# A change to a kernel

A Trainium2 kernel in raw Bass. Each change is traced through the code before it is run; then its result is given, and at the end why.

## The inputs

From the reference program:

~~~python
kernel_name = 'mk_flamingo_gated_d1_seqx_r4_fb8cf6'
~~~

The reference program's inputs, by name, type and shape:

~~~text
x: float32 [16, 256, 512]
ctx_2048: float32 [16, 256, 512]
g_xattn: float32 [1]
g_ffn: float32 [1]
L0_xattn_ssm_kernel: float32 [32, 512]
L0_xattn_D: float32 [32]
L0_ffn_conv_w: float32 [512, 2]
L0_ffn_Wq: float32 [512, 256]
L0_ffn_Wk: float32 [512, 256]
L0_ffn_Wv: float32 [512, 512]
L0_ffn_Wg: float32 [512, 512]
L0_ffn_router_w: float32 [16, 32, 2]
L0_ffn_Wout: float32 [512, 512]
~~~

## The kernel

This version passes the check below. Parts that the changes do not touch are left out, as marked.

~~~python
from contextlib import ExitStack
import numpy as np
import concourse.bass as bass
from concourse import mybir
ALU = mybir.AluOpType
ACT = mybir.ActivationFunctionType
F32 = mybir.dt.float32
F32R = mybir.dt.float32r
AX_X = mybir.AxisListType.X
P = 128
EPS = 1e-5
C_ID, C_MASK, C_RANK, C_COS, C_SIN, C_COLS = 0, 128, 256, 384, 400, 416
def view(ap, dims):
    return bass.AP(tensor=ap.tensor, offset=ap.offset, ap=[ap.ap[0]] + dims)
def can_wait(value):
    return not isinstance(value, int) or value > 0
def flamingo_gated_layer(nc, x, ctx_t, g_xattn, g_ffn, ssm_kernel, ssm_D, conv_w, Wq, Wk, Wv, Wg,
                         router_w, Wout, consts, out):
    NB, ROWS, L = x.shape
    HD = NB // 2
    NH = ROWS // HD
    CH = L // P
    RH, HDV, RATIO = router_w.shape
    DK = Wq.shape[1]
    HDK = DK // RH
    DV = Wv.shape[1]
    NROT = HD // 2
    PAIRS = RH // 2
    FULL = NROT * HD * NB
    HALF = HD // 2 * NB
    EXT = (HD + NROT) * NB
    ROW = HD * NB
    K0, LOG0 = DK, 2 * DK
    V0 = LOG0 + RH
    G0 = V0 + DV
    PROJ = G0 + DV
    xg = x.rearrange("b (h j) l -> h j b l", j=HD)
    og = out.rearrange("b (h j) l -> h j b l", j=HD)
    taps_dram = nc.dram_tensor("taps_dram", (NH, 2, P + L), F32, kind="Internal")
    with ExitStack() as stack:
        def sb(name, *free):
            return stack.enter_context(nc.sbuf_tensor(name, [P, *free], F32))
        def parts(name, *free):
            return [stack.enter_context(nc.sbuf_tensor(f"{name}_{k}", [P, *free], F32R)) for k in ("high", "low")]
        def setup_sb(name, *free):
            return setup.enter_context(nc.sbuf_tensor(name, [P, *free], F32))
        def sem(name):
            return stack.enter_context(nc.semaphore(name))
        const = sb("const", C_COLS)
        w_all_p = parts("w_all", CH, PROJ)
        w_out_p = parts("w_out", CH, L)
# ... lines 52 to 54 left out
        w_mean = sb("w_mean", CH, RH)
# ... lines 56 to 69 left out
        toep = stack.enter_context(nc.sbuf_tensor("toep", [P, 2, 2, L], F32R))
        z_terms = sb("z_terms", CH, 8 * ROW)
        x2 = sb("x2", 4, L)
# ... lines 73 to 90 left out
        setup = ExitStack()
        w_all = setup_sb("w_all", CH, PROJ)
        w_out = setup_sb("w_out", CH, L)
        w_tmp = z_terms[:, :, 0:DV]
        router = setup_sb("router", RH * HDV, RATIO)
        router_d = setup_sb("router_d", RH * HDV)
        taps = setup_sb("taps", P + L)
        taps_p = setup.enter_context(nc.sbuf_tensor("taps_p", [P, 2, P + L], F32R))
        setup.close()
        y_raw = sb("y_raw", CH, P)
        qk_sb = sb("qk_sb", 2 * RH, HDK)
        rot_a = sb("rot_a", 2 * RH, HDK)
        rot_b = sb("rot_b", 2 * RH, HDK)
        v_sb = sb("v_sb", DV)
        gate_sb = sb("gate_sb", DV)
        qke = sb("qke", 2 * RH, RATIO * HDK)
        qeT = sb("qeT", CH, P)
        keT = sb("keT", CH, P)
        att = sb("att", CH, CH, P)
        o_sq = sb("o_sq", RH, HDV)
        oT = sb("oT", CH, P)
        gated = sb("gated", DV)
        out_sb = sb("out_sb", 2, L)
        yT_p = parts("yT", CH, P)
        gatedT_p = parts("gatedT", CH, P)
        bank = [stack.enter_context(nc.psum_tensor(f"bank{i}", [P, 512], F32)) for i in range(8)]
        ident = const[:, C_ID:C_ID + P]
        mask = const[:, C_MASK:C_MASK + P]
        rank = const[:, C_RANK:C_RANK + P]
        s_taps_in, s_taps_out, s_consts, s_gates, s_wv, s_weights, s_wout = (
            sem(n) for n in ("s_taps_in", "s_taps_out", "s_consts", "s_gates", "s_wv", "s_weights", "s_wout"))
        s_x = [sem(f"s_x{i}") for i in range(2)]
        s_kx = [sem(f"s_kx{i}") for i in range(2)]
        s_toep = [sem(f"s_toep{i}") for i in range(2)]
        s_stored = [sem(f"s_stored{i}") for i in range(2)]
        taps_zero, taps_high, taps_ready, gates_ready, wout_ready = (
            sem("taps_zero"), sem("taps_high"), sem("taps_ready"), sem("gates_ready"), sem("wout_ready"))
        w_step, w_centred, w_high, w_ready, half_ready = (
            sem("w_step"), sem("w_centred"), sem("w_high"), sem("w_ready"), sem("half_ready"))
        conv_last_ps = sem("conv_last_ps")
        gatedT_ps, zT_ps, out_ps, logit_ps, q_ps, v_ps, g_ps, cnt_ps = (
            sem(n) for n in ("gatedT_ps", "zT_ps", "out_ps", "logit_ps", "q_ps", "v_ps", "g_ps", "cnt_ps"))
# ... lines 133 to 156 left out
        FIRST, LAST = -2, NH
        def run(eng, step):
            def peeled(h):
                step(h // 2, h % 2, h % 4, 0 <= h - 1, 0 <= h < NH, 0 <= h + 1 < NH, h + 2 < NH)
            for h in range(FIRST, LAST + 1):
                peeled(h)
        SCORE_BANKS = (2, 4, 5, 3)
        PASSES = ((0, 0), (0, 1), (1, 0))
        block = stack.enter_context(nc.Block())
        @block.sync
        def _(eng):
            eng.dma_start(taps[0:NH, P:P + L], ssm_kernel).then_inc(s_taps_in, 16)
            eng.dma_start(d_tap[0:NH, :], ssm_D.rearrange("(h a) -> h a", a=1)).then_inc(s_taps_in, 16)
            eng.dma_start(kx[:, 0, :, :], ctx_t[0]).then_inc(s_kx[0], 16)
            eng.dma_start(const[:, :], consts).then_inc(s_consts, 16)
            eng.dma_start(x_in[:, 0, :], xg[0]).then_inc(s_x[0], 16)
            eng.dma_start(kx[:, 1, :, :], ctx_t[1]).then_inc(s_kx[1], 16)
            eng.wait_ge(taps_ready, 2)
            eng.dma_start(taps_dram.ap(), taps_p[0:NH, :, :].bitcast(F32)).then_inc(s_taps_out, 16)
            eng.wait_ge(s_taps_out, 16)
            def toeplitz(p, h):
                src = taps_dram.ap()[h, 0, :]
                src = bass.AP(tensor=src.tensor, offset=src.offset + 1, ap=[[1, P], [P + L, 2], [1, L]])
                eng.dma_start(toep[:, p, :, :].bitcast(F32), src).then_inc(s_toep[p], 16)
# ... lines 181 to 202 left out
        def _(eng):
            def transpose4(dst, src, last):
                for c in range(CH):
                    ins = nc.tensor.transpose(dst[:, c * P:(c + 1) * P], src(c), ident)
                ins.then_inc(last, 1)
            def add_transposed(h1):
                for c in range(CH):
                    if c == 0:
                        eng.wait_ge(mul_last, h1 + 1)
                    eng.wait_ge(mul_done[c], h1 + 1)
                    for i in range(2 * NROT):
                        ins = nc.tensor.matmul(bank[2][:, c * P:(c + 1) * P], z_terms[:, c, i * ROW:(i + 1) * ROW], ident,
                                               is_transpose=True, start=(c == 0 and i == 0), stop=(i == 2 * NROT - 1),
                                               skip_group_check=True)
                ins.then_inc(xo_ps, 1)
            def conv(p, lc, h1):
                for mc in range(lc + 1):
                    if lc == mc:
                        eng.wait_ge(kv_ready[mc], h1 + 1)
                    for i, (a, b) in enumerate(PASSES):
                        ins = nc.tensor.matmul(bank[lc % 2][:, :], toep[:, 1 - p, a, (lc - mc) * P:(lc - mc + 1) * P],
                                               kv_p[b][:, 1 - p, mc, 0:FULL],
                                               start=(mc == 0 and i == 0), stop=(mc == lc and i == len(PASSES) - 1))
                        if mc == lc and i == len(PASSES) - 1:
                            ins.then_inc(conv_ps[lc], 1)
            def conv_last(p, h1):
                eng.wait_ge(kv_ready[CH - 1], h1 + 1)
                for diag in range(CH):
                    for i, (a, b) in enumerate(PASSES):
                        ins = nc.tensor.matmul(bank[2][:, diag * HALF:CH * HALF], toep[:, 1 - p, a, diag * P:(diag + 1) * P],
                                               kv_p[b][:, 1 - p, 0:CH - diag, FULL:FULL + HALF],
                                               start=(diag == 0 and i == 0), stop=(diag == CH - 1 and i == len(PASSES) - 1),
                                               skip_group_check=True)
                ins.then_inc(conv_last_ps, 1)
            def project(dst, src_p, w_p, c0, cols, done, low_ready, value, passes=range(len(PASSES))):
                for i in passes:
                    a, b = PASSES[i]
                    if a == 1:
                        eng.wait_ge(low_ready, value)
                    for c in range(CH):
                        ins = nc.tensor.matmul(dst[:, 0:cols], src_p[a][:, c, :], w_p[b][:, c, c0:c0 + cols],
                                               start=(i == 0 and c == 0), stop=(i == len(PASSES) - 1 and c == CH - 1))
                        if i == len(PASSES) - 1 and c == CH - 1:
                            ins.then_inc(done, 1)
            eng.wait_ge(s_consts, 16)
            def step(t, p, q, tail, back, front, pre):
                h = 2 * t + p
                def attention_output():
                    for r in range(CH):
                        eng.wait_ge(mask_done[r], h)
                    eng.wait_ge(v_copied, h)
                    for c in range(CH):
                        for r in range(CH):
                            i = CH * c + r
                            ins = nc.tensor.matmul(bank[4][r * HDV:(r + 1) * HDV, c * P:(c + 1) * P],
                                                   v_sb[:, i * HDV:(i + 1) * HDV], att[:, r, c, :], start=True, stop=True)
                    ins.then_inc(oT_ps, 1)
                def scores():
                    eng.wait_ge(keT_sb, h + 1)
# ... lines 262 to 265 left out
                    for c in range(CH):
                        for r in range(CH):
# ... lines 268 to 270 left out
                            if c == CH - 1:
                                ins.then_inc(attn_ps[r], 1)
                if back:
                    eng.wait_ge(z_ready, h + 1)
# ... lines 275 to 293 left out
                if front:
                    if can_wait(h):
                        eng.wait_ge(mask_done[0], h)
                    elif can_wait(h + 1):
                        eng.wait_ge(x2_ready, h + 1)
                    conv_last(p, h + 1)
                if back:
                    if isinstance(h, int) and h == 0:
                        eng.wait_ge(w_ready, CH)
                    eng.wait_ge(y_high, h + 1)
                    if can_wait(h):
                        eng.wait_ge(mask_done[3], h)
# ... lines 306 to 323 left out
                if back:
                    if can_wait(h):
                        eng.wait_ge(o_normed, h)
                    project(bank[4], yT_p, w_all_p, V0, DV, v_ps, y_low, h + 1)
                if front:
                    if pre:
                        eng.wait_ge(qx_ready, h + 3)
# ... lines 331 to 336 left out
                if back:
                    if can_wait(h):
                        eng.wait_ge(mask_done[2], h)
                    project(bank[5], yT_p, w_all_p, G0, DV, g_ps, y_low, h + 1)
                    eng.wait_ge(qke_ready, h + 1)
                    eng.wait_ge(gate_ready, h + 1)
                    transpose4(bank[5], lambda c: qke[:, RH + 4 * c:RH + 4 * c + 4, :], keT_ps)
                    transpose4(bank[3], lambda c: qke[:, 4 * c:4 * c + 4, :], qeT_ps)
                if tail:
                    if isinstance(h, int) and h == 1:
                        eng.wait_ge(w_ready, CH + 1)
                    eng.wait_ge(gatedT_high, h)
                    if back:
                        eng.wait_ge(ratio_ready, h + 1)
# ... lines 351 to 357 left out
        def _(eng):
            eng.dma_start(gates[:, 0:1], g_xattn.rearrange("(a n) -> a n", a=1).partition_broadcast(P)
                          ).then_inc(s_gates, 16)
            eng.dma_start(gates[:, 1:2], g_ffn.rearrange("(a n) -> a n", a=1).partition_broadcast(P)
                          ).then_inc(s_gates, 16)
            eng.dma_start(w_conv[:, :, :], conv_w.rearrange("(c p) k -> p c k", p=P)).then_inc(s_gates, 16)
            eng.dma_start(router[:, :, :], router_w.rearrange("h v r -> (h v) r").partition_broadcast(P)
                          ).then_inc(s_wv, 16)
            eng.dma_start(w_all[:, :, V0:V0 + DV], Wv.rearrange("(c p) n -> p c n", p=P)).then_inc(s_wv, 16)
            def weights_high(c):
                if c == 0:
                    eng.wait_ge(s_weights, 48)
                    eng.wait_ge(w_centred, 1)
                eng.activation(w_all_p[0][:, c, :], w_all[:, c, :], ACT.Copy).then_inc(w_high, 1)
            def output_weights_high():
                eng.wait_ge(s_wout, 16)
                eng.wait_ge(gates_ready, 1)
                eng.activation(w_out[:, :, :], w_out[:, :, :], ACT.Copy, scale=gates[:, 1:2]).then_inc(wout_ready, 1)
                eng.wait_ge(wout_ready, 1)
                eng.activation(w_out_p[0][:, :, :], w_out[:, :, :], ACT.Copy).then_inc(w_high, 1)
            def extend(dst, src, done):
                psum = src[:, :].rearrange("p (c n) -> p c n", c=CH)
                eng.activation(dst[:, :, 0:ROW], psum, ACT.Copy)
                eng.activation(dst[:, :, ROW:EXT], psum[:, :, 0:EXT - ROW], ACT.Copy).then_inc(done, 1)
            eng.wait_ge(taps_zero, 2)
            eng.activation(taps_p[0:NH, 0, :], taps[0:NH, :], ACT.Copy).then_inc(taps_high, 1)
            def kv_round(p, c, h2):
                eng.wait_ge(kv_made[c], h2 + 1)
                if can_wait(h2 - 1):
                    eng.wait_ge(conv_ps[CH - 1], h2 - 1)
                    eng.wait_ge(conv_last_ps, h2 - 1)
                eng.activation(kv_p[0][:, p, c, :], kv[:, c % 2, :], ACT.Copy).then_inc(kv_high[c], 1)
            def step(t, p, q, tail, back, front, pre):
                h = 2 * t + p
                first_step = isinstance(h, int) and h == -2
                setup_step = isinstance(h, int) and h == -1
                if setup_step:
                    weights_high(0)
                if back:
                    eng.wait_ge(zT_ps, h + 1)
                    if can_wait(h):
                        eng.wait_ge(y_low, h)
                    elif isinstance(h, int):
                        eng.wait_ge(w_ready, CH)
                    for c in range(CH):
                        ins = eng.activation(y_raw[:, c, :], bank[7][:, c * P:(c + 1) * P], ACT.Copy,
                                             scale=w_conv[:, c, 1:2])
                    ins.then_inc(y_cur, 1)
                if pre:
                    kv_round(p, 0, h + 2)
# ... lines 408 to 415 left out
                if first_step:
                    eng.wait_ge(s_gates, 48)
                    eng.activation(gates[:, :], gates[:, :], ACT.Tanh).then_inc(gates_ready, 1)
                if setup_step:
                    weights_high(1)
                    weights_high(2)
                if back:
                    eng.wait_ge(y_conv, h + 1)
                    if can_wait(h):
                        eng.wait_ge(g_ps, h)
                    eng.activation(yT_p[0][:, :, :], y_raw[:, :, :], ACT.Silu).then_inc(y_high, 1)
                    eng.wait_ge(y_high, h + 1)
                    eng.activation(y_raw[:, :, :], y_raw[:, :, :], ACT.Silu).then_inc(y_ready, 1)
# ... lines 429 to 431 left out
                        eng.wait_ge(o_summed, h - 1)
                    eng.activation(o_sq[:, :, :], bank[4][:, :].rearrange("p (a n) -> p a n", n=HDV), ACT.Square
                                   ).then_inc(o_squared, 1)
                if isinstance(h, int) and h == 0:
                    output_weights_high()
                if first_step:
                    for w, c0, cols in ((Wq, 0, DK), (Wk, K0, DK), (Wg, G0, DV)):
                        eng.dma_start(w_all[:, :, c0:c0 + cols], w.rearrange("(c p) n -> p c n", p=P)
                                      ).then_inc(s_weights, 16)
                    eng.dma_start(w_out[:, :, :], Wout.rearrange("(c p) n -> p c n", p=P)).then_inc(s_wout, 16)
                if setup_step:
                    weights_high(3)
                if back:
                    eng.wait_ge(q_ps, h + 1)
                    if can_wait(h):
# ... lines 447 to 450 left out
                    eng.activation(qk_sb[:, RH:2 * RH, :], bank[6][:, 0:DK].rearrange("p (a n) -> p a n", n=HDK),
                                   ACT.Copy).then_inc(qk_copied, 1)
                    if can_wait(h):
                        eng.wait_ge(rth1_ready, h)
                    eng.activation(ad[:, :], bank[6][:, DK:DK + RH], ACT.Abs).then_inc(ad_ready, 1)
                    eng.wait_ge(ad_ready, h + 1)
                    eng.activation(th[:, :], ad[:, :], ACT.Tanh, scale=0.5).then_inc(th_ready, 1)
                    eng.wait_ge(th_ready, h + 1)
                    eng.activation(th1[:, :], th[:, :], ACT.Copy, bias=1.0).then_inc(th1_ready, 1)
                if pre:
                    eng.wait_ge(rstd1_ready, h + 3)
                    eng.activation(nmr1[:, :], nmu1[:, :], ACT.Copy, scale=rstd1[:, 0:1]).then_inc(nmr1_ready, 1)
                    if can_wait(h + 2):
                        eng.wait_ge(qT_ps, h + 2)
# ... lines 465 to 472 left out
                if back:
                    eng.wait_ge(v_ps, h + 1)
                    if can_wait(h):
                        eng.wait_ge(oT_ps, h)
                    eng.activation(v_sb[:, :], bank[4][:, :], ACT.Copy).then_inc(v_copied, 1)
                if pre:
                    kv_round(p, 2, h + 2)
                    kv_round(p, 3, h + 2)
# ... lines 481 to 486 left out
                if back:
                    eng.wait_ge(g_ps, h + 1)
                    if can_wait(h):
                        eng.wait_ge(gated_ready, h)
                    eng.activation(gate_sb[:, :], bank[5][:, :], ACT.Silu).then_inc(gate_ready, 1)
                if front:
                    eng.wait_ge(rstd2_ready, h + 2)
                    eng.activation(nmr2[:, :], nmu2[:, :], ACT.Copy, scale=rstd2[:, 0:1]).then_inc(nmr2_ready, 1)
                    if can_wait(h + 1):
                        eng.wait_ge(zT_ps, h + 1)
# ... lines 497 to 511 left out
        def _(eng):
            eng.memset(minus_half[:, :], -0.5).then_inc(half_ready, 1)
            eng.wait_ge(half_ready, 1)
            eng.wait_ge(s_consts, 16)
            def products(t, p, c, h2):
                if c == 0:
                    eng.wait_ge(s_kx[p], 16 * (t + 2))
                if c >= 2:
                    eng.wait_ge(kv_ready[c - 2], h2 + 1)
                elif can_wait(h2):
                    eng.wait_ge(kv_ready[c + 2], h2)
                eng.tensor_tensor(view(kv[:, c % 2, 0:FULL], [[ROW, NROT], [1, ROW]]),
                                  view(kx[:, p, c, 0:ROW], [[0, NROT], [1, ROW]]),
                                  view(kx[:, p, c, 0:ROW], [[NB, NROT], [1, ROW]]), ALU.mult)
                eng.tensor_tensor(kv[:, c % 2, FULL:FULL + HALF], kx[:, p, c, 0:HALF],
                                  kx[:, p, c, HALF:2 * HALF], ALU.mult).then_inc(kv_made[c], 1)
            def kv_rest(p, c, h2):
                eng.wait_ge(kv_high[c], h2 + 1)
                eng.tensor_tensor(kv_p[1][:, p, c, :], kv[:, c % 2, :], kv_p[0][:, p, c, :].bitcast(F32), ALU.subtract
                                  ).then_inc(kv_ready[c], 1)
            def rsqrt(dst, src, n, ready, value, done):
                eng.wait_ge(ready, value)
                eng.tensor_tensor(dst[:, 0:n], src[:, 0:n], minus_half[:, 0:n], ALU.pow).then_inc(done, 1)
            def step(t, p, q, tail, back, front, pre):
                h = 2 * t + p
# ... lines 537 to 545 left out
                if back:
# ... lines 547 to 549 left out
                    eng.tensor_tensor(rot_a[:, :, :], qk_sb[:, :, :], view(const[:, C_COS:C_COS + 1], [[0, 2 * RH], [1, HDK]]),
                                      ALU.mult).then_inc(rot_prod, 1)
                    hf = HDK // 2
                    for a in range(2):
                        s = const[:, C_SIN + a * hf:C_SIN + a * hf + 1]
                        eng.tensor_tensor(rot_b[:, :, a * hf:(a + 1) * hf], qk_sb[:, :, (1 - a) * hf:(2 - a) * hf],
                                          view(s, [[0, 2 * RH], [1, hf]]), ALU.mult).then_inc(rot_prod, 1)
                    eng.wait_ge(rot_prod, 3 * h + 3)
                    eng.tensor_tensor(rot_a[:, :, :], rot_a[:, :, :], rot_b[:, :, :], ALU.add).then_inc(rot_ready, 1)
                if pre:
                    products(t, p, 2, h + 2)
# ... lines 561 to 567 left out
        def _(eng):
            eng.memset(taps[0:NH, 0:P], 0.0).then_inc(taps_zero, 1)
            eng.wait_ge(s_taps_in, 32)
            eng.tensor_tensor(taps[0:NH, P:P + 1], taps[0:NH, P:P + 1], d_tap[0:NH, :], ALU.add).then_inc(taps_zero, 1)
            eng.memset(u[:, :], 0.0).then_inc(taps_ready, 1)
            eng.wait_ge(taps_high, 1)
            eng.tensor_tensor(taps_p[0:NH, 1, :], taps[0:NH, :], taps_p[0:NH, 0, :].bitcast(F32), ALU.subtract
                              ).then_inc(taps_ready, 1)
            def prepare_weights():
                wv = w_all[:, :, V0:V0 + DV]
                eng.wait_ge(s_wv, 32)
                eng.tensor_tensor(router_d[:, :], router[:, :, 1], router[:, :, 0], ALU.subtract).then_inc(w_step, 1)
                eng.wait_ge(w_step, 1)
                eng.tensor_tensor(w_tmp, wv, view(router_d[:, 0:1], [[0, CH], [1, DV]]), ALU.mult
                                  ).then_inc(w_step, 1)
                eng.wait_ge(w_step, 2)
                for c in range(CH):
                    eng.tensor_reduce(w_all[:, c, LOG0:LOG0 + RH],
                                  w_tmp[:, c, :].rearrange("p (h v) -> p h v", v=HDV), AX_X, ALU.add
                                      ).then_inc(w_step, 1)
                for c in range(CH):
                    eng.tensor_reduce(w_mean[:, c, :], wv[:, c, :].rearrange("p (h v) -> p h v", v=HDV), AX_X, ALU.add
                                      ).then_inc(w_step, 1)
                eng.wait_ge(w_step, 2 + 2 * CH)
                eng.tensor_scalar(w_mean[:, :, :], w_mean[:, :, :], 1.0 / HDV, None, ALU.mult).then_inc(w_step, 1)
                eng.wait_ge(w_step, 3 + 2 * CH)
                for c in range(CH):
                    per_head = wv[:, c, :].rearrange("p (h v) -> p h v", v=HDV)
                    ins = eng.tensor_tensor(per_head, per_head, view(w_mean[:, c, 0:1], [[1, RH], [0, HDV]]), ALU.subtract)
                ins.then_inc(w_centred, 1)
            def weights_low(c):
                eng.wait_ge(w_high, c + 1)
                eng.tensor_tensor(w_all_p[1][:, c, :], w_all[:, c, :], w_all_p[0][:, c, :].bitcast(F32), ALU.subtract
                                  ).then_inc(w_ready, 1)
            def output_weights_low():
                eng.wait_ge(w_high, CH + 1)
                eng.tensor_tensor(w_out_p[1][:, :, :], w_out[:, :, :], w_out_p[0][:, :, :].bitcast(F32), ALU.subtract
                                  ).then_inc(w_ready, 1)
            def multiply(p, lc, h1):
                eng.wait_ge(conv_ps[lc], h1 + 1)
                if lc == 0:
                    eng.wait_ge(qx_ready, h1 + 1)
                    if can_wait(h1):
                        eng.wait_ge(xo_ps, h1)
                q = qx[:, 1 - p, lc, 0:1]
                y = bank[lc % 2]
                eng.tensor_tensor(view(z_terms[:, lc, 0:1], [[ROW, NROT], [1, ROW]]),
                                  view(y[:, 0:1], [[ROW, NROT], [1, ROW]]),
                                  view(q, [[NB, NROT], [1, ROW]]), ALU.mult)
                first = 4 * ROW + NB
                eng.tensor_tensor(view(z_terms[:, lc, first:first + 1], [[ROW + NB, NROT - 1], [1, ROW]]),
                                  view(y[:, ROW:ROW + 1], [[ROW, NROT - 1], [1, ROW]]),
                                  view(q, [[0, NROT - 1], [1, ROW]]), ALU.mult).then_inc(mul_done[lc], 1)
            def mask_scores(r):
                eng.tensor_tensor(att[:, r, :, :], bank[SCORE_BANKS[r]][:, :].rearrange("p (c n) -> p c n", c=CH),
                                  view(mask[:, 0:1], [[0, CH], [1, P]]), ALU.mult).then_inc(mask_done[r], 1)
            def expand():
                eng.tensor_tensor(view(qke[:, 0, 0:1], [[RATIO * HDK, 2 * RH], [HDK, RATIO], [1, HDK]]),
                                  view(rot_a[:, 0, 0:1], [[HDK, 2 * RH], [0, RATIO], [1, HDK]]),
                                  view(sel[:, 0, 0, 0:1], [[RATIO, 2 * RH], [1, RATIO], [0, HDK]]),
                                  ALU.mult).then_inc(qke_ready, 1)
            def multiply_last(p, h1):
                eng.wait_ge(conv_last_ps, h1 + 1)
                y = view(bank[2][:, 0:1], [[HALF, CH], [NB, 4], [1, NB]])
                q = qx[:, 1 - p, 0, :]
                a, b = 4 * ROW, 7 * ROW + HALF
                eng.tensor_tensor(view(z_terms[:, 0, a:a + 1], [[8 * ROW, CH], [ROW + NB, 4], [1, NB]]), y,
                                  view(q[:, HALF:HALF + 1], [[EXT, CH], [NB, 4], [1, NB]]), ALU.mult)
                eng.tensor_tensor(view(z_terms[:, 0, b:b + 1], [[8 * ROW, CH], [NB, 4], [1, NB]]), y,
                                  view(q[:, 0:1], [[EXT, CH], [NB, 4], [1, NB]]), ALU.mult).then_inc(mul_last, 1)
            def step(t, p, q, tail, back, front, pre):
                h = 2 * t + p
# ... lines 640 to 642 left out
                if back:
                    eng.wait_ge(y_cur, h + 1)
                    for c in range(CH):
                        cur = y_raw[:, c, :].rearrange("p (j l) -> p j l", l=NB)[:, :, 1:NB]
                        prev = bank[7][:, c * P:(c + 1) * P].rearrange("p (j l) -> p j l", l=NB)[:, :, 0:NB - 1]
                        ins = eng.scalar_tensor_tensor(out=cur, in0=prev, scalar=w_conv[:, c, 0:1], in1=cur,
                                                       op0=ALU.mult, op1=ALU.add)
                    ins.then_inc(y_conv, 1)
                if front:
                    multiply(p, 1, h + 1)
                if setup_step:
                    weights_low(1)
                if back:
                    eng.wait_ge(y_high, h + 1)
                    eng.wait_ge(y_ready, h + 1)
                    eng.tensor_tensor(yT_p[1][:, :, :], y_raw[:, :, :], yT_p[0][:, :, :].bitcast(F32), ALU.subtract
                                      ).then_inc(y_low, 1)
                if pre:
                    eng.wait_ge(s_x[p], 16 * (t + 2))
                    eng.bn_stats(stats1[:, :], x_in[:, p, :]).then_inc(bn1_done, 1)
                    eng.wait_ge(bn1_done, h + 3)
# ... lines 664 to 668 left out
                    eng.tensor_scalar(nmu1[:, :], mv1[:, 0:1], -1.0, None, ALU.mult)
                    eng.tensor_scalar(ve1[:, :], mv1[:, 1:2], EPS, None, ALU.add).then_inc(ve1_ready, 1)
                if front:
                    multiply(p, 2, h + 1)
                if tail:
                    eng.wait_ge(o_squared, h)
                    eng.tensor_reduce(o_var[:, :], o_sq[:, :, :], AX_X, ALU.add).then_inc(o_summed, 1)
                    eng.wait_ge(o_summed, h)
                    eng.wait_ge(eps_ready, h)
                    eng.scalar_tensor_tensor(out=o_ve[:, :], in0=o_var[:, :], scalar=1.0 / HDV, in1=eps_w[:, :],
                                             op0=ALU.mult, op1=ALU.add).then_inc(o_ve_ready, 1)
                if front:
                    multiply_last(p, h + 1)
                if back:
# ... lines 683 to 688 left out
                    eng.tensor_scalar(sel[:, :, :, 1], d, 0.0, None, ALU.is_gt)
                    eng.tensor_scalar(u[:, :], bank[6][:, DK:DK + RH], 0.0, 0.5, ALU.is_gt, ALU.subtract).then_inc(u_ready, 1)
                if setup_step:
                    weights_low(2)
                if isinstance(h, int) and h == 0:
                    output_weights_low()
                if isinstance(h, int) and h == -2:
                    prepare_weights()
                    weights_low(0)
                if tail:
                    eng.wait_ge(o_rstd_ready, h)
                    if can_wait(h - 1):
                        eng.wait_ge(gatedT_ps, h - 1)
                    eng.tensor_tensor(gated[:, :].rearrange("p (a n) -> p a n", n=HDV),
                                      bank[4][:, :].rearrange("p (a n) -> p a n", n=HDV),
                                      view(o_rstd[:, 0:1], [[1, RH], [0, HDV]]), ALU.mult).then_inc(o_normed, 1)
                    eng.wait_ge(o_normed, h)
                    eng.wait_ge(gate_ready, h)
                    eng.tensor_tensor(gated[:, :], gated[:, :], gate_sb[:, :], ALU.mult).then_inc(gated_ready, 1)
                if back:
                    eng.wait_ge(th1_ready, h + 1)
# ... lines 710 to 712 left out
                if back:
                    eng.wait_ge(cnt_ps, h + 1)
                    eng.wait_ge(rth1_ready, h + 1)
                    eng.tensor_tensor(ratio[:, :], rth1[:, :], bank[6][:, 0:RH], ALU.mult).then_inc(ratio_ready, 1)
                    eng.wait_ge(ratio_ready, h + 1)
                    eng.scalar_tensor_tensor(out=eps_w[:, :], in0=ratio[:, :], scalar=4 * EPS, in1=ratio[:, :],
                                             op0=ALU.mult, op1=ALU.mult).then_inc(eps_ready, 1)
                    eng.wait_ge(rot_ready, h + 1)
                    if can_wait(h):
                        eng.wait_ge(keT_ps, h)
                        eng.wait_ge(qeT_ps, h)
                    expand()
                if front:
                    eng.wait_ge(xo_ps, h + 2)
                    if isinstance(h, int) and h == -1:
                        eng.wait_ge(gates_ready, 1)
                    eng.scalar_tensor_tensor(out=x2[:, (q + 1) % 4, :], in0=bank[2][:, :], scalar=gates[:, 0:1],
                                             in1=x_in[:, 1 - p, :], op0=ALU.mult, op1=ALU.add).then_inc(x2_ready, 1)
                    eng.wait_ge(x2_ready, h + 2)
                    eng.bn_stats(stats2[:, :], x2[:, (q + 1) % 4, :]).then_inc(bn2_done, 1)
                    eng.wait_ge(bn2_done, h + 2)
                    eng.memset(held[:, :], 0.0)
# ... lines 735 to 738 left out
                    eng.tensor_scalar(nmu2[:, :], mv2[:, 0:1], -1.0, None, ALU.mult)
                    eng.tensor_scalar(ve2[:, :], mv2[:, 1:2], EPS, None, ALU.add).then_inc(ve2_ready, 1)
                if tail:
                    eng.wait_ge(gatedT_high, h)
                    eng.tensor_tensor(gatedT_p[1][:, :, :], bank[7][:, :].rearrange("p (c n) -> p c n", c=CH),
                                      gatedT_p[0][:, :, :].bitcast(F32), ALU.subtract).then_inc(gatedT_ready, 1)
                if setup_step:
                    weights_low(3)
                if isinstance(h, int) and h == 0:
                    eng.wait_ge(w_ready, CH + 1)
                if tail:
                    eng.wait_ge(out_ps, h)
                    if not isinstance(h, int) or h >= 3:
# ... lines 752 to 754 left out
                if back:
                    for r in range(CH):
                        eng.wait_ge(attn_ps[r], h + 1)
                        if r == 0 and can_wait(h):
                            eng.wait_ge(oT_ps, h)
                        mask_scores(r)
            run(eng, step)
def shape_constants(NB, HDK):
    p = np.arange(P)
    pos = p % NB
    same = (p[:, None] // NB == p[None, :] // NB) & (pos[:, None] <= pos[None, :])
    inv = (np.float32(1.0) / np.float32(10000.0) ** (np.arange(0, HDK, 2, dtype=np.float32) / np.float32(HDK)))
    f = pos[:, None].astype(np.float32) * inv[None, :].astype(np.float32)
    cos, sin = np.cos(f), np.sin(f)
    rank = same + np.diag(pos + 1.0)
    parts = [np.eye(P), same * HDK ** -0.5, rank, cos, cos, -sin, sin]
    return np.concatenate([a.astype(np.float32) for a in parts], axis=1)
_NAMES = ["x", "ctx_2048", "g_xattn", "g_ffn", "L0_xattn_ssm_kernel", "L0_xattn_D", "L0_ffn_conv_w", "L0_ffn_Wq",
          "L0_ffn_Wk", "L0_ffn_Wv", "L0_ffn_Wg", "L0_ffn_router_w", "L0_ffn_Wout"]
def context_columns(ctx, HD, NH):
    NB, ROWS, L = ctx.shape
    a = ctx.reshape(NB, NH, HD, L // P, P)[..., ::-1].transpose(1, 4, 3, 2, 0)
    a = np.concatenate([a, a[:, :, :, :HD // 2]], axis=3)
    return np.ascontiguousarray(a.reshape(NH, P, L // P, (HD + HD // 2) * NB))
def kernel(**inputs):
# ... lines 780 to 783 left out
    for name in _NAMES:
# ... lines 785 to 789 left out
        args.append(nc.dram_tensor(f"in_{name}", a.shape, mybir.dt.from_np(a.dtype), kind="ExternalInput").ap())
    c = shape_constants(inputs["x"].shape[0], inputs["L0_ffn_Wq"].shape[1] // inputs["L0_ffn_router_w"].shape[0])
    arrays["shape_consts"] = c
    args.append(nc.dram_tensor("shape_consts", c.shape, F32, kind="ExternalInput").ap())
    args.append(nc.dram_tensor("out_x", inputs["x"].shape, F32, kind="ExternalOutput").ap())
# ... lines 795 to 798 left out
~~~

## The check

Each version is built for the chip and then run in the instruction-level simulator with its race detector on. The run must end, and the outputs must be finite and agree with the reference within bounds. A version can fail by a data race, a semaphore race, a deadlock, NaN or inf, wrong values, a read of memory that it has not written, or a refusal by the build. The simulator fills memory that was never written with NaN and refuses most reads of bytes that still belong to an earlier tile.

## Change 1, to the kernel above

~~~diff
--- before.py
+++ after.py
@@ -91,42 +91,44 @@
         setup = ExitStack()
         w_all = setup_sb("w_all", CH, PROJ)
         w_out = setup_sb("w_out", CH, L)
-        w_tmp = z_terms[:, :, 0:DV]
+        w_tmp = x2
         router = setup_sb("router", RH * HDV, RATIO)
         router_d = setup_sb("router_d", RH * HDV)
         taps = setup_sb("taps", P + L)
         taps_p = setup.enter_context(nc.sbuf_tensor("taps_p", [P, 2, P + L], F32R))
         setup.close()
+        att = sb("att", CH, CH, P)
+        out_sb = sb("out_sb", 2, L)
+        gated = sb("gated", DV)
+        oT = sb("oT", CH, P)
+        o_sq = sb("o_sq", RH, HDV)
+        gatedT_p = parts("gatedT", CH, P)
+        gate_sb = sb("gate_sb", DV)
+        qeT = sb("qeT", CH, P)
+        keT = sb("keT", CH, P)
+        qke = sb("qke", 2 * RH, RATIO * HDK)
         y_raw = sb("y_raw", CH, P)
         qk_sb = sb("qk_sb", 2 * RH, HDK)
         rot_a = sb("rot_a", 2 * RH, HDK)
         rot_b = sb("rot_b", 2 * RH, HDK)
+        yT_p = parts("yT", CH, P)
         v_sb = sb("v_sb", DV)
-        gate_sb = sb("gate_sb", DV)
-        qke = sb("qke", 2 * RH, RATIO * HDK)
-        qeT = sb("qeT", CH, P)
-        keT = sb("keT", CH, P)
-        att = sb("att", CH, CH, P)
-        o_sq = sb("o_sq", RH, HDV)
-        oT = sb("oT", CH, P)
-        gated = sb("gated", DV)
-        out_sb = sb("out_sb", 2, L)
-        yT_p = parts("yT", CH, P)
-        gatedT_p = parts("gatedT", CH, P)
         bank = [stack.enter_context(nc.psum_tensor(f"bank{i}", [P, 512], F32)) for i in range(8)]
         ident = const[:, C_ID:C_ID + P]
         mask = const[:, C_MASK:C_MASK + P]
         rank = const[:, C_RANK:C_RANK + P]
-        s_taps_in, s_taps_out, s_consts, s_gates, s_wv, s_weights, s_wout = (
-            sem(n) for n in ("s_taps_in", "s_taps_out", "s_consts", "s_gates", "s_wv", "s_weights", "s_wout"))
+        s_taps_in, s_taps_out, s_consts, s_gates, s_router, s_wv, s_wqk, s_wg, s_wout = (
+            sem(n) for n in ("s_taps_in", "s_taps_out", "s_consts", "s_gates", "s_router", "s_wv", "s_wqk", "s_wg", "s_wout"))
         s_x = [sem(f"s_x{i}") for i in range(2)]
         s_kx = [sem(f"s_kx{i}") for i in range(2)]
         s_toep = [sem(f"s_toep{i}") for i in range(2)]
         s_stored = [sem(f"s_stored{i}") for i in range(2)]
         taps_zero, taps_high, taps_ready, gates_ready, wout_ready = (
             sem("taps_zero"), sem("taps_high"), sem("taps_ready"), sem("gates_ready"), sem("wout_ready"))
-        w_step, w_centred, w_high, w_ready, half_ready = (
-            sem("w_step"), sem("w_centred"), sem("w_high"), sem("w_ready"), sem("half_ready"))
+        w_step, w_logit, w_mean_done, w_centred, half_ready = (
+            sem("w_step"), sem("w_logit"), sem("w_mean_done"), sem("w_centred"), sem("half_ready"))
+        qkl_high, g_high, v_high, wout_high = (sem(n) for n in ("qkl_high", "g_high", "v_high", "wout_high"))
+        qkl_low, g_low, v_low, wout_low = (sem(n) for n in ("qkl_low", "g_low", "v_low", "wout_low"))
         conv_last_ps = sem("conv_last_ps")
         gatedT_ps, zT_ps, out_ps, logit_ps, q_ps, v_ps, g_ps, cnt_ps = (
             sem(n) for n in ("gatedT_ps", "zT_ps", "out_ps", "logit_ps", "q_ps", "v_ps", "g_ps", "cnt_ps"))
@@ -298,8 +300,8 @@
                         eng.wait_ge(x2_ready, h + 1)
                     conv_last(p, h + 1)
                 if back:
-                    if isinstance(h, int) and h == 0:
-                        eng.wait_ge(w_ready, CH)
+                    if h == 0:
+                        eng.wait_ge(qkl_low, 1)
                     eng.wait_ge(y_high, h + 1)
                     if can_wait(h):
                         eng.wait_ge(mask_done[3], h)
@@ -324,6 +326,8 @@
                 if back:
                     if can_wait(h):
                         eng.wait_ge(o_normed, h)
+                    if h == 0:
+                        eng.wait_ge(v_low, 1)
                     project(bank[4], yT_p, w_all_p, V0, DV, v_ps, y_low, h + 1)
                 if front:
                     if pre:
@@ -337,14 +341,16 @@
                 if back:
                     if can_wait(h):
                         eng.wait_ge(mask_done[2], h)
+                    if h == 0:
+                        eng.wait_ge(g_low, 1)
                     project(bank[5], yT_p, w_all_p, G0, DV, g_ps, y_low, h + 1)
                     eng.wait_ge(qke_ready, h + 1)
                     eng.wait_ge(gate_ready, h + 1)
                     transpose4(bank[5], lambda c: qke[:, RH + 4 * c:RH + 4 * c + 4, :], keT_ps)
                     transpose4(bank[3], lambda c: qke[:, 4 * c:4 * c + 4, :], qeT_ps)
                 if tail:
-                    if isinstance(h, int) and h == 1:
-                        eng.wait_ge(w_ready, CH + 1)
+                    if h == 1:
+                        eng.wait_ge(wout_low, 1)
                     eng.wait_ge(gatedT_high, h)
                     if back:
                         eng.wait_ge(ratio_ready, h + 1)
@@ -361,26 +367,23 @@
             eng.dma_start(gates[:, 1:2], g_ffn.rearrange("(a n) -> a n", a=1).partition_broadcast(P)
                           ).then_inc(s_gates, 16)
             eng.dma_start(w_conv[:, :, :], conv_w.rearrange("(c p) k -> p c k", p=P)).then_inc(s_gates, 16)
-            eng.dma_start(router[:, :, :], router_w.rearrange("h v r -> (h v) r").partition_broadcast(P)
-                          ).then_inc(s_wv, 16)
-            eng.dma_start(w_all[:, :, V0:V0 + DV], Wv.rearrange("(c p) n -> p c n", p=P)).then_inc(s_wv, 16)
-            def weights_high(c):
-                if c == 0:
-                    eng.wait_ge(s_weights, 48)
-                    eng.wait_ge(w_centred, 1)
-                eng.activation(w_all_p[0][:, c, :], w_all[:, c, :], ACT.Copy).then_inc(w_high, 1)
+            def round_weights(c0, cols, done):
+                eng.activation(w_all_p[0][:, :, c0:c0 + cols], w_all[:, :, c0:c0 + cols], ACT.Copy).then_inc(done, 1)
             def output_weights_high():
                 eng.wait_ge(s_wout, 16)
                 eng.wait_ge(gates_ready, 1)
                 eng.activation(w_out[:, :, :], w_out[:, :, :], ACT.Copy, scale=gates[:, 1:2]).then_inc(wout_ready, 1)
                 eng.wait_ge(wout_ready, 1)
-                eng.activation(w_out_p[0][:, :, :], w_out[:, :, :], ACT.Copy).then_inc(w_high, 1)
+                eng.activation(w_out_p[0][:, :, :], w_out[:, :, :], ACT.Copy).then_inc(wout_high, 1)
             def extend(dst, src, done):
                 psum = src[:, :].rearrange("p (c n) -> p c n", c=CH)
                 eng.activation(dst[:, :, 0:ROW], psum, ACT.Copy)
                 eng.activation(dst[:, :, ROW:EXT], psum[:, :, 0:EXT - ROW], ACT.Copy).then_inc(done, 1)
             eng.wait_ge(taps_zero, 2)
             eng.activation(taps_p[0:NH, 0, :], taps[0:NH, :], ACT.Copy).then_inc(taps_high, 1)
+            eng.dma_start(router[:, :, :], router_w.rearrange("h v r -> (h v) r").partition_broadcast(P)
+                          ).then_inc(s_router, 16)
+            eng.dma_start(w_all[:, :, V0:V0 + DV], Wv.rearrange("(c p) n -> p c n", p=P)).then_inc(s_wv, 16)
             def kv_round(p, c, h2):
                 eng.wait_ge(kv_made[c], h2 + 1)
                 if can_wait(h2 - 1):
@@ -391,14 +394,10 @@
                 h = 2 * t + p
                 first_step = isinstance(h, int) and h == -2
                 setup_step = isinstance(h, int) and h == -1
-                if setup_step:
-                    weights_high(0)
                 if back:
                     eng.wait_ge(zT_ps, h + 1)
                     if can_wait(h):
                         eng.wait_ge(y_low, h)
-                    elif isinstance(h, int):
-                        eng.wait_ge(w_ready, CH)
                     for c in range(CH):
                         ins = eng.activation(y_raw[:, c, :], bank[7][:, c * P:(c + 1) * P], ACT.Copy,
                                              scale=w_conv[:, c, 1:2])
@@ -416,9 +415,6 @@
                 if first_step:
                     eng.wait_ge(s_gates, 48)
                     eng.activation(gates[:, :], gates[:, :], ACT.Tanh).then_inc(gates_ready, 1)
-                if setup_step:
-                    weights_high(1)
-                    weights_high(2)
                 if back:
                     eng.wait_ge(y_conv, h + 1)
                     if can_wait(h):
@@ -432,15 +428,21 @@
                         eng.wait_ge(o_summed, h - 1)
                     eng.activation(o_sq[:, :, :], bank[4][:, :].rearrange("p (a n) -> p a n", n=HDV), ACT.Square
                                    ).then_inc(o_squared, 1)
-                if isinstance(h, int) and h == 0:
-                    output_weights_high()
+                if h == 0:
+                    eng.wait_ge(w_centred, 1)
+                    round_weights(V0, DV, v_high)
                 if first_step:
-                    for w, c0, cols in ((Wq, 0, DK), (Wk, K0, DK), (Wg, G0, DV)):
-                        eng.dma_start(w_all[:, :, c0:c0 + cols], w.rearrange("(c p) n -> p c n", p=P)
-                                      ).then_inc(s_weights, 16)
+                    for w, c0 in ((Wq, 0), (Wk, K0)):
+                        eng.dma_start(w_all[:, :, c0:c0 + DK], w.rearrange("(c p) n -> p c n", p=P)).then_inc(s_wqk, 16)
+                    eng.dma_start(w_all[:, :, G0:G0 + DV], Wg.rearrange("(c p) n -> p c n", p=P)).then_inc(s_wg, 16)
                     eng.dma_start(w_out[:, :, :], Wout.rearrange("(c p) n -> p c n", p=P)).then_inc(s_wout, 16)
                 if setup_step:
-                    weights_high(3)
+                    eng.wait_ge(s_wg, 16)
+                    round_weights(G0, DV, g_high)
+                    eng.wait_ge(s_wqk, 32)
+                    eng.wait_ge(w_logit, 1)
+                    round_weights(0, V0, qkl_high)
+                    output_weights_high()
                 if back:
                     eng.wait_ge(q_ps, h + 1)
                     if can_wait(h):
@@ -573,36 +575,40 @@
             eng.wait_ge(taps_high, 1)
             eng.tensor_tensor(taps_p[0:NH, 1, :], taps[0:NH, :], taps_p[0:NH, 0, :].bitcast(F32), ALU.subtract
                               ).then_inc(taps_ready, 1)
-            def prepare_weights():
-                wv = w_all[:, :, V0:V0 + DV]
-                eng.wait_ge(s_wv, 32)
+            def per_head(c):
+                return w_all[:, c, V0:V0 + DV].rearrange("p (h v) -> p h v", v=HDV)
+            def router_products():
+                eng.wait_ge(s_router, 16)
                 eng.tensor_tensor(router_d[:, :], router[:, :, 1], router[:, :, 0], ALU.subtract).then_inc(w_step, 1)
                 eng.wait_ge(w_step, 1)
-                eng.tensor_tensor(w_tmp, wv, view(router_d[:, 0:1], [[0, CH], [1, DV]]), ALU.mult
+                eng.wait_ge(s_wv, 16)
+                eng.tensor_tensor(w_tmp[:, :, :], w_all[:, :, V0:V0 + DV], view(router_d[:, 0:1], [[0, CH], [1, DV]]), ALU.mult
                                   ).then_inc(w_step, 1)
+            def logit_weights():
                 eng.wait_ge(w_step, 2)
                 for c in range(CH):
-                    eng.tensor_reduce(w_all[:, c, LOG0:LOG0 + RH],
-                                  w_tmp[:, c, :].rearrange("p (h v) -> p h v", v=HDV), AX_X, ALU.add
-                                      ).then_inc(w_step, 1)
+                    ins = eng.tensor_reduce(w_all[:, c, LOG0:LOG0 + RH],
+                                            w_tmp[:, c, :].rearrange("p (h v) -> p h v", v=HDV), AX_X, ALU.add)
+                ins.then_inc(w_logit, 1)
+            def value_means():
                 for c in range(CH):
-                    eng.tensor_reduce(w_mean[:, c, :], wv[:, c, :].rearrange("p (h v) -> p h v", v=HDV), AX_X, ALU.add
-                                      ).then_inc(w_step, 1)
-                eng.wait_ge(w_step, 2 + 2 * CH)
-                eng.tensor_scalar(w_mean[:, :, :], w_mean[:, :, :], 1.0 / HDV, None, ALU.mult).then_inc(w_step, 1)
-                eng.wait_ge(w_step, 3 + 2 * CH)
+                    ins = eng.tensor_reduce(w_mean[:, c, :], per_head(c), AX_X, ALU.add)
+                ins.then_inc(w_mean_done, 1)
+                eng.wait_ge(w_mean_done, 1)
+                eng.tensor_scalar(w_mean[:, :, :], w_mean[:, :, :], 1.0 / HDV, None, ALU.mult).then_inc(w_mean_done, 1)
+            def centre_values():
+                eng.wait_ge(w_mean_done, 2)
                 for c in range(CH):
-                    per_head = wv[:, c, :].rearrange("p (h v) -> p h v", v=HDV)
-                    ins = eng.tensor_tensor(per_head, per_head, view(w_mean[:, c, 0:1], [[1, RH], [0, HDV]]), ALU.subtract)
+                    ins = eng.tensor_tensor(per_head(c), per_head(c), view(w_mean[:, c, 0:1], [[1, RH], [0, HDV]]), ALU.subtract)
                 ins.then_inc(w_centred, 1)
-            def weights_low(c):
-                eng.wait_ge(w_high, c + 1)
-                eng.tensor_tensor(w_all_p[1][:, c, :], w_all[:, c, :], w_all_p[0][:, c, :].bitcast(F32), ALU.subtract
-                                  ).then_inc(w_ready, 1)
+            def weights_low(c0, cols, high, done):
+                eng.wait_ge(high, 1)
+                eng.tensor_tensor(w_all_p[1][:, :, c0:c0 + cols], w_all[:, :, c0:c0 + cols],
+                                  w_all_p[0][:, :, c0:c0 + cols].bitcast(F32), ALU.subtract).then_inc(done, 1)
             def output_weights_low():
-                eng.wait_ge(w_high, CH + 1)
+                eng.wait_ge(wout_high, 1)
                 eng.tensor_tensor(w_out_p[1][:, :, :], w_out[:, :, :], w_out_p[0][:, :, :].bitcast(F32), ALU.subtract
-                                  ).then_inc(w_ready, 1)
+                                  ).then_inc(wout_low, 1)
             def multiply(p, lc, h1):
                 eng.wait_ge(conv_ps[lc], h1 + 1)
                 if lc == 0:
@@ -651,12 +657,14 @@
                 if front:
                     multiply(p, 1, h + 1)
                 if setup_step:
-                    weights_low(1)
+                    logit_weights()
                 if back:
                     eng.wait_ge(y_high, h + 1)
                     eng.wait_ge(y_ready, h + 1)
                     eng.tensor_tensor(yT_p[1][:, :, :], y_raw[:, :, :], yT_p[0][:, :, :].bitcast(F32), ALU.subtract
                                       ).then_inc(y_low, 1)
+                if h == 0:
+                    weights_low(V0, DV, v_high, v_low)
                 if pre:
                     eng.wait_ge(s_x[p], 16 * (t + 2))
                     eng.bn_stats(stats1[:, :], x_in[:, p, :]).then_inc(bn1_done, 1)
@@ -689,12 +697,11 @@
                     eng.tensor_scalar(sel[:, :, :, 1], d, 0.0, None, ALU.is_gt)
                     eng.tensor_scalar(u[:, :], bank[6][:, DK:DK + RH], 0.0, 0.5, ALU.is_gt, ALU.subtract).then_inc(u_ready, 1)
                 if setup_step:
-                    weights_low(2)
-                if isinstance(h, int) and h == 0:
+                    weights_low(0, V0, qkl_high, qkl_low)
+                if h == 0:
                     output_weights_low()
-                if isinstance(h, int) and h == -2:
-                    prepare_weights()
-                    weights_low(0)
+                if h == -2:
+                    router_products()
                 if tail:
                     eng.wait_ge(o_rstd_ready, h)
                     if can_wait(h - 1):
@@ -722,6 +729,8 @@
                         eng.wait_ge(keT_ps, h)
                         eng.wait_ge(qeT_ps, h)
                     expand()
+                if setup_step:
+                    value_means()
                 if front:
                     eng.wait_ge(xo_ps, h + 2)
                     if isinstance(h, int) and h == -1:
@@ -743,9 +752,10 @@
                     eng.tensor_tensor(gatedT_p[1][:, :, :], bank[7][:, :].rearrange("p (c n) -> p c n", c=CH),
                                       gatedT_p[0][:, :, :].bitcast(F32), ALU.subtract).then_inc(gatedT_ready, 1)
                 if setup_step:
-                    weights_low(3)
-                if isinstance(h, int) and h == 0:
-                    eng.wait_ge(w_ready, CH + 1)
+                    centre_values()
+                    weights_low(G0, DV, g_high, g_low)
+                if h == 0:
+                    eng.wait_ge(wout_low, 1)
                 if tail:
                     eng.wait_ge(out_ps, h)
                     if not isinstance(h, int) or h >= 3:
~~~

### Trace

1. Hunks in diff order.
   - `w_tmp` moves from `z_terms[:, :, 0:DV]` to `x2`. The ten tensors that begin with `att` and end with `qke` now precede `y_raw`, and `yT_p` goes before `v_sb`.
   - Semaphores: `s_wv`/`s_weights` become `s_router`, `s_wv`, `s_wqk`, `s_wg`. `w_high`/`w_ready` split into `qkl_`, `g_`, `v_`, `wout_` pairs with `high`/`low`. `w_logit` and `w_mean_done` are new.
   - PE: waits on `qkl_low`, `v_low`, `g_low` at h=0, and on `wout_low` at h=1.
   - Scalar: router and Wv DMAs are issued after `taps_high`. Rounding goes by column group. `output_weights_high` moves to h=-1. The wait on `w_ready` before the first `y_raw` write is removed.
   - Vector: `prepare_weights` splits into `router_products` (h=-2), `logit_weights`, `value_means` and `centre_values` (h=-1). `weights_low` goes by column group, the V group at h=0.

2. Shapes. `bank[2][:, 0:CH * HALF]` and `[[HALF, CH], [NB, 4], [1, NB]]` give HALF = 4·NB, so HD = 8 and NROT = 4. The four transposed P-wide chunks fill a 512-column bank, so CH = 4 and L = 512. `z_terms` slices of ROW transpose to 128, so ROW = 128 and NB = 16. `v_sb[:, i * HDV:...]` with i to 15 and `bank[4][r * HDV...]` over 128 partitions give HDV = 32, RH = 16, DV = 512. The cosine block has 16 columns, so HDK = 16 and DK = 256. Two router columns are used, and `qke[:, 4c:4c+4, :]` must be 128 wide, so RATIO = 2. V0 = 528, G0 = 1040, PROJ = 1552.

3. `w_tmp = x2`. `x2` is [P, 4, 512], which matches [CH, DV]. The write is in `router_products` at h=-2 and the reads are in `logit_weights` at h=-1, after `w_step` reaches 2. Does an x2 write come between? The first printed one is `x2[:, (q + 1) % 4, :]` at h=-1, slot 0, later on Vector. Before it stands `weights_low(0, V0, qkl_high, qkl_low)`, whose `qkl_high` comes after `eng.wait_ge(w_logit, 1)` on Scalar. Closed. The move also keeps `multiply` at h=-1 off the scratch.

4. Overlay offsets from the setup base, in bytes per partition. `w_all` 4·1552·4 = 24832: 0–24832. `w_out` 8192: 24832–33024. `router` 4096: to 37120. `router_d` 2048: to 39168. `taps` 2560: to 41728. `taps_p` 5120: to 46848.

5. New tenants after `setup.close()`: `att` 0–8192, `out_sb` to 12288, `gated` to 14336, `oT` to 16384, `o_sq` to 18432, `gatedT` to 22528, `gate_sb` to 24576, `qeT` to 26624, `keT` to 28672, `qke` to 32768, `y_raw` 32768–34816, `qk_sb` to 36864, `rot_a` to 38912, `rot_b` to 40960, `yT` to 45056, `v_sb` to 47104. The sum equals the old one, so space is unchanged. All operands remain SBUF or allowed PSUM reads.

6. `y_raw` begins at 32768, but `w_out` ends at 33024. The 16 logit columns cost 4·16·4 = 256 bytes and push `w_out` that far. So `y_raw[:, 0, 0:64]` lies on `w_out[:, 3, 448:512]`. Is the last read of `w_out` before the first write of `y_raw`?

7. Scalar reads of `w_out` are in `output_weights_high`, at h=-1, before the h=0 `y_raw` write on the same engine. Those are in order. The Vector read is `output_weights_low()`, at `h == 0`, after the `u` computation. The Scalar write of `y_raw` at h=0 waits only `zT_ps` ≥ 1; no `wout_low` stands there.

8. Vector at h=0 runs `eng.wait_ge(y_cur, h + 1)` and updates `y_raw` for the convolution. Then it waits `y_high` and `y_ready`, the latter posted by the in-place Silu. Only afterwards does it reach `output_weights_low`. Every schedule therefore has the final Silu data in those 256 bytes when `w_out[:, :, :]` is read. `w_out_p[1][:, 3, 448:512]` becomes silu(y) − w_high rather than the rounding remainder.

9. Could this be reported as a race first? The h=0 writes are ordered before the read by `y_cur` and `y_ready`. The next write, at h=1, waits `zT_ps` ≥ 2. The printed path begins with the head-1 `x2` write, which Vector issues after `output_weights_low`; the Trainium skill's VectorE page says nothing lets DVE reorder, and its ScalarE/VectorE queues are strict FIFO. The lines from `x2` to `zT_ps` are partly left out, but `z_ready` and `nmr2` point to that dependence. A race there is possible but not shown.

10. Other tenants. `qke`, `qeT`, `keT` lie on `w_out`: `expand()` is later on Vector in h=0, and the others follow `qke_ready`. `gate_sb` covers V and G bytes of chunk 3: it follows `g_ps`, which follows PE waits on `v_low` and `g_low`. `att` is written at the end of Vector h=0. `qk_sb`, `rot_a`, `rot_b` cover router data, consumed before `w_logit`. `yT` and `v_sb` lie on taps storage; the toeplitz loads after `s_taps_out` feed the conv that leads to `zT_ps`. All close.

11. Deadlock. Scalar h=-1 waits `w_logit`, posted by Vector after `multiply(p, 1, ...)`, which needs PE convs fed by `kv_round`; later Scalar rounds c=2 and c=3 feed head 1. The lines feeding head 0 were run at h=-2. Vector then waits `qkl_high`. At h=0 Scalar waits `w_centred` from h=-1, and Vector waits `v_high` after `y_low`. No cycle shows in the printed lines.

12. Weight values. `w_mean_done` reaches 1 then 2; centring follows both. V rounding waits `w_centred`. The logits are reduced from products of uncentred V as before. `round_weights(0, V0, ...)` covers 0–528, G 1040–1552, V 528–1040: complete, with DMA waits 32 and 16.

13. Effect of step 8: the output projection adds gated_high × (silu(y) − w_high) over 128 rows for output columns 448–511, in pass (0,1), for every head. The values are finite and of activation size, far above a remainder. The certain fault is this ordered overwrite; the possible h=1 race ranks below it. The forecast is finite but wrong outputs.

Verdict before the run: it gives wrong values (chance of passing: 6 in 100).

### Result

The version read memory that it had not written, or went out of bounds.

~~~text
RuntimeError: Attempt to read data for sbuf tensor w_out (id: 52) accessed memory that's potentially conflicting with
  - y_raw (line 42, 
~~~

## Trying a fix

Steps 6 to 8 hold: the refused read of `w_out` (id 52) is `output_weights_low`, and `y_raw` (line 42, where the message is cut) owns the shared bytes 32768–33024. A repair must put only tensors first written after that read on `w_out`.

~~~diff
--- before.py
+++ after.py
@@ -90,6 +90,4 @@
         o_rstd = sb("o_rstd", RH)
         setup = ExitStack()
-        w_all = setup_sb("w_all", CH, PROJ)
-        w_out = setup_sb("w_out", CH, L)
         w_tmp = x2
         router = setup_sb("router", RH * HDV, RATIO)
@@ -97,15 +95,7 @@
         taps = setup_sb("taps", P + L)
         taps_p = setup.enter_context(nc.sbuf_tensor("taps_p", [P, 2, P + L], F32R))
+        w_all = setup_sb("w_all", CH, PROJ)
+        w_out = setup_sb("w_out", CH, L)
         setup.close()
-        att = sb("att", CH, CH, P)
-        out_sb = sb("out_sb", 2, L)
-        gated = sb("gated", DV)
-        oT = sb("oT", CH, P)
-        o_sq = sb("o_sq", RH, HDV)
-        gatedT_p = parts("gatedT", CH, P)
-        gate_sb = sb("gate_sb", DV)
-        qeT = sb("qeT", CH, P)
-        keT = sb("keT", CH, P)
-        qke = sb("qke", 2 * RH, RATIO * HDK)
         y_raw = sb("y_raw", CH, P)
         qk_sb = sb("qk_sb", 2 * RH, HDK)
@@ -114,4 +104,14 @@
         yT_p = parts("yT", CH, P)
         v_sb = sb("v_sb", DV)
+        att = sb("att", CH, CH, P)
+        out_sb = sb("out_sb", 2, L)
+        gated = sb("gated", DV)
+        oT = sb("oT", CH, P)
+        o_sq = sb("o_sq", RH, HDV)
+        gate_sb = sb("gate_sb", DV)
+        gatedT_p = parts("gatedT", CH, P)
+        qeT = sb("qeT", CH, P)
+        keT = sb("keT", CH, P)
+        qke = sb("qke", 2 * RH, RATIO * HDK)
         bank = [stack.enter_context(nc.psum_tensor(f"bank{i}", [P, 512], F32)) for i in range(8)]
         ident = const[:, C_ID:C_ID + P]
~~~

Now `y_raw` and `qk_sb` lie on `router`, `w_all` starts at 13824 and `w_out` at 38656. Only `v_sb`, ending at 14336, reaches early into `w_all`, and its write follows `v_ps` and `v_low`. `gatedT`, `qeT`, `keT` and `qke` on `w_out` are written after its last read. The total stays 47104 and no semaphore changes, so deadlock risk does not grow. The remaining risk is a fault in left-out lines that the refusal hid. Chance of passing: 87 in 100.

The patched version passed the check.

The run confirms that the new layout passes; it tests no hunk alone, and the patched version was not run on a chip. The patch cures the fault, adds no wait and keeps every setup overlay. "A repair must put only tensors" is too strong: the layout could stay if the early write were made to wait for the read. For `y_raw` a wait on `wout_low` alone would deadlock, because Vector waits for `y_cur` in the same step before it reaches `output_weights_low()`; that call would also have to move ahead of the `y_cur` wait. The try is also wrong that "Only `v_sb`" reaches early into `w_all`: `gate_sb`, at 32768–34816, lies on chunk 3 of `w_all` and is first written in the same step. That is safe, because its write follows `g_ps`, which comes after the PE waits on `qkl_low`, `v_low` and `g_low`. That `qeT` and `keT` are written late rests on left-out lines, which the forecast guessed at.

## Why change 1 failed

The deciding rule comes from the check's statement: most reads of bytes that now belong to another tensor are refused. Before the change, `w_out` lay under `att`, `o_sq`, `oT` and `gated`, none written before `output_weights_low()`, while `y_raw` lay on `w_all` behind the wait on `w_ready`.

A chip would be harmed (not run): the semaphores order the overwrite before the read, so `w_out_p[1]` would get activation data for output columns 448–511.

The trace in hindsight. Steps 6 to 8 found the pair, the 256 bytes and the order. Step 13 then went wrong: "The forecast is finite but wrong outputs." It followed the values as a chip would and never tested the read against the stated check, which "refuses most reads of bytes that still belong to an earlier tile". Most reads of a tensor through its old name after another tensor has written its bytes fall under that ownership check, and the run stops before any output is compared.

Step 9 asked only about a race and left out that check. Its doubt about h=1 does not arise in the patched version, where `y_raw` no longer touches `w_out`. Its source for queue order is also misnamed: that ScalarE and VectorE queues are strict FIFO is stated in the Trainium skill's page "TensorE: Matmul & The Clock Gate".

Step 10's "`gate_sb` covers V and G bytes of chunk 3" is true and can be made exact. `w_all` chunk 3 spans 18624–24832, with G at 22784–24832, so `gate_sb` at 22528–24576 covers the last 256 bytes of V and most of G. Its closure through `v_low` and `g_low` holds. The same step is wrong that `rot_b` covers only router data: at 38912–40960 it covers the last 256 bytes of `router_d` and 1792 bytes of `taps`, so its first write also had to be compared with the last read of `taps`.

To carry over. When overlaid tensors are reordered, recompute the byte ranges and compare each new tenant's first write with the old tenant's last read. If the write comes first, this checker stops at most such reads, before wrong values can be compared.
